# A change to a kernel

A Trainium2 kernel in raw Bass. Each change is traced through the code before it is run; then its result is given, and at the end why.

## The inputs

From the reference program:

~~~python
kernel_name = 'mk_flamingo_gated_d2_seqx_r4_a01b9a'
~~~

The reference program's inputs, by name, type and shape:

~~~text
x: float32 [4, 512, 256]
ctx_1024: float32 [4, 512, 256]
mask_BxS2_bf1: bool [4, 512]
mask_Bx1xSxS2_if1: int32 [4, 1, 512, 512]
g_xattn: float32 [2]
g_ffn: float32 [2]
L0_xattn_Wq: float32 [256, 256]
L0_xattn_bq: float32 [256]
L0_xattn_Wk: float32 [256, 256]
L0_xattn_bk: float32 [256]
L0_xattn_Wv: float32 [256, 256]
L0_xattn_bv: float32 [256]
L0_xattn_Wp: float32 [256, 256]
L0_xattn_bp: float32 [256]
L0_ffn_w1: float32 [1024, 256]
L0_ffn_b1: float32 [1024]
L0_ffn_w2: float32 [256, 1024]
L0_ffn_b2: float32 [256]
L1_xattn_W_q: float32 [256, 256]
L1_xattn_b_q: float32 [256]
L1_xattn_W_k: float32 [256, 256]
L1_xattn_b_k: float32 [256]
L1_xattn_W_v: float32 [256, 256]
L1_xattn_b_v: float32 [256]
L1_xattn_W_o: float32 [256, 256]
L1_xattn_b_o: float32 [256]
L1_ffn_w_router: float32 [8, 256]
L1_ffn_w1_stack: float32 [8, 256, 256]
L1_ffn_w2_stack: float32 [8, 256, 256]
L1_ffn_ws1: float32 [512, 256]
L1_ffn_ws2: float32 [256, 512]
~~~

## The kernel

This version passes the check below. Parts that the changes do not touch are left out, as marked.

~~~python
from contextlib import ExitStack
import numpy as np
import concourse.bass as bass
from concourse import mybir
F32 = mybir.dt.float32
BF16 = mybir.dt.bfloat16
I32 = mybir.dt.int32
U32 = mybir.dt.uint32
U16 = mybir.dt.uint16
U8 = mybir.dt.uint8
ALU = mybir.AluOpType
ACT = mybir.ActivationFunctionType
AX = mybir.AxisListType
P = 128
B, S, D = 4, 512, 256
HEADS, HD = 16, 16
NT = S // P
KT = D // P
HID = 1024
HT = HID // P
EXPERTS, EF, SF = 8, 256, 512
UNITS = EXPERTS + 1
EPS = 1e-5
# ... lines 24 to 39 stand in the diff
def unit_start(e):
# ... lines 41 to 77 stand in the diff
    with ctx:
        def sb(name, shape, dt=F32):
            return ctx.enter_context(nc.sbuf_tensor(name, shape, dt))
        def sem(name):
            return ctx.enter_context(nc.semaphore(name))
        x = sb("x_tok", [P, B * NT, D])
        big = sb("operands", [P, 2 * 2 * HEADS * S], BF16)
        q_op = big[:, 0:2 * HEADS * S].rearrange("p (s h n) -> p s h n", s=2, h=HEADS)
        k_op = big[:, 2 * HEADS * S:].rearrange("p (s h n) -> p s h n", s=2, h=HEADS)
        probs = sb("probs", [P, 2, 4, S])
        parts = sb("parts", [P, ITEMS, 3, S], BF16)
        ctx_k = sb("ctx_k", [P, KT, S])
        ctx_v = sb("ctx_v", [P, KT, S])
        xn = sb("xn", [P, NT, D])
        xnT = sb("xnT", [P, KT, S])
# ... lines 93 to 99 stand in the diff
        o_feat = sb("o_feat", [P, KT, S])
        w_att = sb("w_att", [P, 4, KT, D])
        bqk = sb("bqk", [P, 2, ITEMS])
        bv_bc = sb("bv_bc", [P, D])
# ... lines 104 to 107 left out
        ident = sb("ident", [P, P])
# ... lines 109 to 114 left out
        tok_gate = sb("tok_gate", [P, B * NT])
        mrow8 = sb("mrow8", [1, S], U8)
        mask_row = sb("mask_row", [1, S], BF16)
        stats = sb("stats", [P, NT, 6])
# ... lines 119 to 126 stand in the diff
        rot_tmp = m_stage[:, 0, :].bitcast(F32)
        m_on = sb("m_on", [P, NT, S], BF16)
        m_add_q = sb("m_add_q", [P, 2, NT, S], BF16)
        m_add_k = sb("m_add_k", [P, 3, NT, S], BF16)
        row_any = sb("row_any", [P, 2, NT])
        any_bc, any_big = tables[:, 0, :], tables[:, 1, :]
        junk = v_tmp[:, 0, :].bitcast(BF16)
        ps = ctx.enter_context(nc.psum_tensor("ps", [P, 8, S], F32))
        ST_BANK, MAX_BANK, PV_BANK, A_BANK, B_BANK = (0, 1, 2), (3, 4), 5, 6, 7
        x_in = [sem(f"x_in{n}") for n in range(B)]
        const_in = sem("const_in")
        w_in = sem("w_in")
        const_ok = sem("const_ok")
        gate_ok = sem("gate_ok")
        chain = sem("dve_chain")
        ln_done = sem("ln_done")
        a_filled, a_drained = sem("a_filled"), sem("a_drained")
        b_filled, b_drained = sem("b_filled"), sem("b_drained")
        ctxk_in, ctxv_in = sem("ctxk_in"), sem("ctxv_in")
# ... lines 146 to 152 stand in the diff
        max_filled, max_drained = sem("max_filled"), sem("max_drained")
        st_filled, exp_done = sem("st_filled"), sem("exp_done")
        pv_done, heads_out = sem("pv_done"), sem("heads_out")
        v_ready = sem("v_ready")
        m_split = sem("m_split")
        key_ok = sem("key_ok")
        x_upd = sem("x_upd")
        mstage_in = sem("mstage_in")
        m_stage_free = sem("m_stage_free")
        rows_in = sem("rows_in")
        out_done = sem("out_done")
        m_ready = sem("m_ready")
# ... lines 165 to 176 stand in the diff
            "ln", "t_filled", "t_drained", "u_filled", "u_drained", "h_ready", "d_filled", "d_drained",
            "w_in", "w_ok", "r_filled", "g_diff", "g_exp", "gate", "x_done")) for l in range(2)]
        FROM_ONE = {"pe": ("t_filled", "d_filled"), "act": ("t_drained", "u_drained"), "dve": ("d_drained", "gate")}
        def count_from_one(eng, who):
            for l in range(2):
                for k in FROM_ONE[who]:
                    eng.sem_inc(ff[l][k], 1)
        alpha_ok = sem("alpha_ok")
        w2_sums = sem("w2_sums")
        stood = sem("stood")
        chain0, chain1 = sem("dve_chain_ff0"), sem("dve_chain_ff1")
        U_BANK, D_BANK, T_BANK, R_BANK = (0, 1, 2, 3), (4, 5), 6, 7
# ... lines 189 to 195 left out
        w2_abs = fview[:, 12288:12288 + HT * D].rearrange("p (k n) -> p k n", k=HT)
# ... lines 197 to 206 left out
        top = sb("top", [P, NT, 8])
        top_i = sb("top_i", [P, NT, 8], U32)
        top_f = sb("top_f", [P, NT, 2])
        g_w = sb("g_w", [P, NT, 4])
# ... lines 211 to 217 stand in the diff
            def load(dst, src, s):
                sp.dma_start(dst, src).then_inc(s, 16)
            def load_weights(l):
                if l:
                    sp.wait_ge(b_drained, B_END[0])
                    sp.wait_ge(x_upd, 2 * B)
# ... lines 224 to 226 left out
                load(bv_bc[:, :], d[f"l{l}_bv"].partition_broadcast(P), w_in)
                load(bo_bc[:, :], d[f"l{l}_bo"].partition_broadcast(P), w_in)
            def load_ctx(dst, n, s):
                load(dst[:, :, :], d["ctxT"][n].rearrange("(k p) n -> p k n", p=P), s)
# ... lines 231 to 285 stand in the diff
                    sp.wait_ge(maskrow, g)
                load(mrow8[:, :], d["mask_row"][n:n + 1, :], mrow_in)
            load(x[:, 0:NT, :], d["x"][0].rearrange("(t p) n -> p t n", p=P), x_in[0])
            load(ident[:, :], d["ident"], const_in)
# ... lines 290 to 296 left out
            load_weights(0)
            ctx_k_load(0, 0)
            for n in range(1, B):
                load(x[:, n * NT:(n + 1) * NT, :], d["x"][n].rearrange("(t p) n -> p t n", p=P), x_in[n])
# ... lines 301 to 337 stand in the diff
                    load(w1_s, d["w1T"].rearrange("(k p) n -> p k n", p=P), w)
                    load(w1_n, d["w1"].rearrange("(k p) n -> p k n", p=P), w)
                    load(w2_s, d["w2T"].rearrange("(k p) n -> p k n", p=P), w)
                    load(b1_col[:, :], d["b1"], w)
# ... lines 342 to 348 left out
            with sp.Fori(0, B) as n:
                sp.wait_ge(ff[1]["d_drained"], 1 + n * 2 * UNITS + 2 * UNITS)
                sp.dma_start(out[bass.ds(n, 1), :, :].rearrange("a (t p) n -> p (a t) n", p=P),
                             x[:, bass.ds(n * NT, NT), :]).then_inc(out_done, 16)
# ... lines 353 to 359 stand in the diff
            pool.tensor_copy(ident_b[:, :], ident[:, :]).then_inc(const_ok, 1)
            def attention(l):
                for _, kind, n, k in plans[l]:
# ... lines 363 to 369 stand in the diff
                            pool.wait_ge(split_done, item)
                        pool.tensor_tensor(rest[:, :], src, parts[:, k, 0, :], ALU.subtract).then_inc(rest_done, 1)
                    if kind == "D":
                        pool.wait_ge(mid_done, item + 1)
                        pool.wait_ge(rest_done, item + 1)
                        pool.tensor_tensor(parts[:, k, 2, :], rest[:, :], parts[:, k, 1, :],
                                           ALU.subtract).then_inc(split_done, 1)
# ... lines 377 to 379 left out
            with pool.Fori(0, B) as n:
                for e in range(UNITS):
                    for t in range(unit_tiles(e)):
# ... lines 383 to 385 left out
                        pool.tensor_tensor(h, h, h, ALU.mult).then_inc(s["h_ready"], 1)
        @block.scalar
        def _(act):
# ... lines 389 to 391 left out
            def attention(l):
                for e in plans[l]:
# ... lines 394 to 404 left out
                    if kind == "STEP":
                        G = STEPS * g + k
# ... lines 407 to 473 left out
        def _(pe):
            def bank_a(e):
                if a_order[e] > 1:
                    pe.wait_ge(a_drained, a_order[e] - 1)
                return ps[:, A_BANK, :]
            def bank_b(e):
# ... lines 480 to 498 stand in the diff
                mm = pe.matmul(ps[:, ST_BANK[o % 3], :], k_op[0:ST_K, sl, h, kt * P:(kt + 1) * P],
                               q_op[0:ST_K, sl, h, :], start=True, stop=(l == 0))
                if l:
                    mm = pe.matmul(ps[:, ST_BANK[o % 3], :], ident_b[:, :], m_add_k[:, g % 3, kt, :],
                                   start=False, stop=True)
                mm.then_inc(st_filled, 1)
            def value_product(g, s):
                G, kt = STEPS * g + s, s % 4
                if s == 0:
                    pe.wait_ge(v_ready, g + 1)
                pe.wait_ge(exp_done, 4 * G + 4)
# ... lines 510 to 516 stand in the diff
                for e in plans[l]:
                    _, kind, n, k = e
                    g = batch(l, n)
                    if kind == "T":
                        bank = bank_a(e)
                        pe.wait_ge(ln_done, g + 1)
# ... lines 523 to 529 stand in the diff
                            mm = pe.matmul(bank, ones_b[:, :], m_on[:, t, :], start=(t == 0), stop=(t == NT - 1))
                        mm.then_inc(b_filled, 1)
                    if kind == "J":
# ... lines 533 to 542 stand in the diff
                        mm.then_inc(a_filled, 1)
                    if kind == "R":
                        bank = bank_b(e)
                        pe.wait_ge(a_drained, a_order[(l, "J", n, k)])
# ... lines 547 to 557 stand in the diff
                        for t in range(2):
                            tok = (2 * k + t) * P
                            for c in range(KT):
                                mm = pe.matmul(bank[:, t * D:(t + 1) * D], ctx_v[:, c, tok:tok + P],
# ... lines 562 to 582 stand in the diff
                        bank = bank_b(e)
                        pe.wait_ge(heads_out, 4 * g + k + 1)
                        for t in range(NT):
                            mm = pe.transpose(bank[:, t * P:(t + 1) * P], o_heads[:, k % 2, t * P:(t + 1) * P],
                                              ident[:, :])
                        mm.then_inc(b_filled, 1)
                    if kind == "OF":
                        bank = bank_a(e)
                        pe.wait_ge(b_drained, b_order[(l, "OT", n, 3)])
                        for t in range(NT):
                            mm = pe.transpose(bank[:, t * P:(t + 1) * P], o_tok[:, t, k * P:(k + 1) * P], ident[:, :])
                        mm.then_inc(a_filled, 1)
                    if kind == "OP":
                        bank = bank_b(e)
                        pe.wait_ge(a_drained, a_order[(l, "OF", n, 1)])
# ... lines 598 to 616 left out
            def up0(n):
                s = ff[0]
                pe.wait_ge(s["t_drained"], 1 + n * KT + KT)
                for t in range(HT):
                    pe.wait_ge(s["u_drained"], 1 + n * HT + max(0, t - 3))
                    for c in range(KT):
                        mm = pe.matmul(ps[:, U_BANK[t % 4], :], w1_s[:, c, t * P:(t + 1) * P], xnT[:, c, :],
                                       start=(c == 0), stop=(c == KT - 1))
                    mm.then_inc(s["u_filled"], 1)
            def down0(n):
                s = ff[0]
                pe.wait_ge(s["u_drained"], 1 + n * HT + HT)
                for half in range(2):
                    pe.wait_ge(s["d_drained"], 1 + n * 2)
                    for t in range(2):
                        tok = (2 * half + t) * P
                        for c in range(HT):
                            mm = pe.matmul(ps[:, D_BANK[half], t * D:(t + 1) * D], hid[:, c, tok:tok + P],
                                           w2_s[:, c, :], start=(c == 0), stop=(c == HT - 1))
# ... lines 636 to 648 stand in the diff
            pe.wait_ge(alpha_ok, 2)
            with pe.Fori(0, B - 1) as n:
                up0(n)
                tokens(s, n + 1)
# ... lines 653 to 655 left out
            pe.wait_ge(s["u_drained"], 1 + HT * B)
            pe.wait_ge(s["d_drained"], 1 + 2 * B)
            pe.wait_ge(s["t_drained"], 1 + KT * B)
# ... lines 659 to 661 left out
            def route(n):
                pe.wait_ge(s["t_drained"], 1 + n * KT + KT)
# ... lines 664 to 704 left out
        def _(dve):
            links = [0]
            def link(ins):
                links[0] += 1
                ins.then_inc(chain, 1)
                dve.wait_ge(chain, links[0])
# ... lines 711 to 734 left out
            def attention(l):
                for e in plans[l]:
                    _, kind, n, k = e
                    g = batch(l, n)
                    item = ITEMS * g + k
                    if kind == "LN":
                        if l == 0:
                            dve.wait_ge(x_in[n], 16)
                        else:
                            dve.wait_ge(ff[0]["x_done"], 2 * n + 2)
                        if n:
                            dve.wait_ge(a_filled, a_order[(l, "T", n - 1, 1)])
                        elif l:
# ... lines 748 to 754 stand in the diff
                            dve.wait_ge(rest_done, item)
                        dve.tensor_tensor(rot_tmp, ps[:, B_BANK, :], sin_t, ALU.mult).then_inc(b_drained, 1)
                        link(dve.tensor_tensor(rotated[:, :], f[:, k, :], cos_t, ALU.mult))
# ... lines 758 to 808 stand in the diff
                            dve.wait_ge(v_ready, g + 1)
                        else:
                            link(last)
                    if kind == "OT":
                        dve.wait_ge(b_filled, b_order[e])
                        if g and k == 0:
                            pl, pn = divmod(g - 1, B)
                            dve.wait_ge(a_filled, a_order[(pl, "OF", pn, 1)])
                        heads = ps[:, B_BANK, :].rearrange("p (t j c) -> p t j c", t=NT, j=4)
                        link(dve.reciprocal(rec[:, :, :].unsqueeze(3), heads[:, :, :, HD:HD + 1]))
                        dve.tensor_tensor(o_tok[:, :, 64 * k:64 * k + 64].rearrange("p t (j c) -> p t j c", j=4),
                                          heads[:, :, :, 0:HD], rec[:, :, :].unsqueeze(3).to_broadcast([P, NT, 4, HD]),
                                          ALU.mult).then_inc(b_drained, 1)
                    if kind == "OP":
                        dve.wait_ge(b_filled, b_order[e])
                        dve.tensor_tensor(upd[:, :, :], ps[:, B_BANK, :].rearrange("p (t n) -> p t n", t=2),
                                          bo_bc[:, :].unsqueeze(1).to_broadcast([P, 2, D]), ALU.add).then_inc(b_drained, 1)
                        dve.wait_ge(b_drained, b_order[e])
                        for t in range(2):
                            r = n * NT + 2 * k + t
                            gt = tok_gate[:, r:r + 1] if l == 0 else tanhg[:, 1:2]
                            last = dve.scalar_tensor_tensor(x[:, r, :], upd[:, t, :], gt, x[:, r, :], ALU.mult, ALU.add)
                        last.then_inc(x_upd, 1)
                        dve.wait_ge(x_upd, 2 * g + k + 1)
# ... lines 833 to 871 stand in the diff
                    dve.tensor_reduce(to, bank, AX.X, ALU.max).then_inc(max_drained, 1)
                else:
                    dve.wait_ge(max_drained, o)
                    dve.tensor_tensor_reduce(junk, bank, m_add_q[:, (g - B) % 2, qt, :], 1.0, LOWEST,
# ... lines 876 to 882 stand in the diff
            attention(0)
            def ff_norm(s, l, n, count):
                dve.wait_ge(x_upd, n * 2 + 2 + 2 * B * l)
                dve.wait_ge(s["t_filled"], 1 + n * KT)
                layer_norm(x[:, bass.ds(n * NT, NT), :], count).then_inc(s["ln"], 1)
            s = ff[0]
            dve.wait_ge(a_filled, A_END[0])
# ... lines 890 to 892 left out
            dve.tensor_scalar(alpha1[:, :], alpha1[:, :], 1.0 / D, None, ALU.mult).then_inc(alpha_ok, 1)
            dve.wait_ge(w2_sums, 1)
            dve.tensor_scalar(alpha2[:, :], ps[:, D_BANK[0], 0:D], 1.0 / HID, None, ALU.mult).then_inc(alpha_ok, 1)
# ... lines 896 to 975 left out
    rot = np.zeros((P, P), np.float32)
# ... lines 977 to 986 left out
def kernel(x, ctx_1024, mask_BxS2_bf1, mask_Bx1xSxS2_if1, g_xattn, g_ffn,
# ... lines 988 to 993 left out
    A = np.asarray
    key_mask = A(mask_BxS2_bf1).view(np.uint8)
    pair_mask = A(mask_Bx1xSxS2_if1)[:, 0]
    arrays = {
        "x": A(x), "ctxT": A(ctx_1024).transpose(0, 2, 1), "g_xattn": A(g_xattn), "g_ffn": A(g_ffn),
# ... lines 999 to 1008 stand in the diff
        "we2T": A(L1_ffn_w2_stack).transpose(0, 2, 1), "ws1T": A(L1_ffn_ws1).T, "ws2T": A(L1_ffn_ws2).T,
        **tables_of_shape(),
    }
# ... lines 1012 to 1019 left out
~~~

## The check

Each version is built for the chip and then run in the instruction-level simulator with its race detector on. The run must end, and the outputs must be finite and agree with the reference within bounds. A version can fail by a data race, a semaphore race, a deadlock, NaN or inf, wrong values, a read of memory that it has not written, or a refusal by the build. The simulator fills memory that was never written with NaN and refuses most reads of bytes that still belong to an earlier tile.

## Change 1, to the kernel above

~~~diff
--- before.py
+++ after.py
@@ -24,16 +24,17 @@
 BIG = 1e30
 LOWEST = -3e38
 SCALE = HD ** -0.5
-VW = 32
+VW = HD + 1
 PARTS = 6 * HD
 MAX_K = PARTS + 1
 ST_K = MAX_K + 3
 Q_PART = [0, 1, 2, 0, 1, 0]
 K_PART = [0, 0, 0, 1, 1, 2]
 ITEMS = 4
-READS = 2 * (3 + 6) + 1
+FILLS = (6 + 6 + 1, 6 + 6)
 CONSTS = 8
 LN_LINKS, GATE_LINKS = 21, 20
+LAG = 6
 STEPS = 16
 def unit_tiles(e):
     return (SF if e == 0 else EF) // P
@@ -41,37 +42,51 @@
     return sum(unit_tiles(j) for j in range(e))
 TILES = unit_start(UNITS)
 def plan_layer(masked):
-    def prep_at(n, s):
-        rot = not masked
-        table = {
-            0: [("LN", 0)], 2: [("T", 0), ("T", 1)] + ([("C", 0)] if masked else []),
-            3: [("J", 0)], 4: [("J", 1)] + ([("R", 0)] if rot else []),
-            5: [("H", 0)], 6: [("J", 2), ("D", 0)] + ([("R", 1)] if rot else []),
-            7: [("H", 1)], 8: [("J", 3), ("D", 1)] + ([("R", 2)] if rot else []),
-            9: [("H", 2)], 10: [("D", 2)] + ([("R", 3)] if rot else []),
-            11: [("H", 3)], 13: [("D", 3)],
-        }
-        return [(kind, n, k) for kind, k in table.get(s, [])] if n < B else []
-    plan = []
-    for s in range(STEPS):
-        plan += prep_at(0, s)
-    for s in range(STEPS):
-        plan += [("MAX", 0, s)] + prep_at(1, s)
-    plan.append(("M", 0, 0))
-    for n in range(B):
-        plan += [("V", n, 0), ("V", n, 1)]
-        for s in range(STEPS):
-            plan.append(("STEP", n, s))
-            if s and s % 4 == 0:
-                plan.append(("E", n, s // 4 - 1))
-            if s > 4 and s % 4 == 1:
-                plan.append(("OT", n, s // 4 - 1))
-            plan += prep_at(n + 2, s)
-        plan.append(("PV", n, STEPS - 1))
-        plan.append(("E", n, 3))
-        if n + 1 < B:
-            plan.append(("M", n + 1, 0))
-        plan += [("OT", n, 3), ("OF", n, 0), ("OF", n, 1), ("OP", n, 0), ("OP", n, 1)]
+    rot = not masked
+    prep = {2: [("LN", 0)], 3: [("T", 0), ("T", 1)], 4: [("J", 0)], 5: [("J", 1)], 6: [("H", 0)],
+            7: [("D", 0), ("H", 1)], 8: [("D", 1)], 9: [("J", 2)], 10: [("J", 3)],
+            11: [("H", 2)], 12: [("D", 2), ("H", 3)], 13: [("D", 3)]}
+    if rot:
+        for at, k in ((5, 0), (6, 1), (10, 2), (11, 3)):
+            prep[at] = [("R", k)] + prep[at] if at in (6, 11) else prep[at] + [("R", k)]
+        prep[6] = [("H", 0), ("R", 1)]
+        prep[11] = [("H", 2), ("R", 3)]
+    else:
+        for at, k in ((8, 0), (10, 1), (11, 2), (12, 3)):
+            prep[at] = prep.get(at, []) + [("C", k)]
+        prep[12] = [("C", 3)]
+        prep[13] = [("C", 4), ("H", 2)]
+        prep[14] = [("D", 2), ("H", 3)]
+        prep[15] = [("D", 3)]
+        prep[11] = [("C", 2)]
+    plan = [(kind, 0, k) for v in sorted(prep) for kind, k in prep[v]]
+    plan += [("F", 0, 0), ("F", 0, 1), ("V", 0, 0), ("V", 0, 1)]
+    for q in range(-LAG, B * STEPS + 5):
+        if q < 0:
+            plan.append(("MAX", 0, q + LAG))
+        elif q < B * STEPS:
+            plan.append(("STEP", q // STEPS, q % STEPS))
+        if q == B * STEPS:
+            plan.append(("PV", B - 1, STEPS - 1))
+        done = q + LAG - 1
+        if 0 <= done < B * STEPS and done % 4 == 3:
+            plan.append(("M", done // STEPS, done % STEPS // 4))
+        if q >= 4 and q % 4 == 0 and q <= B * STEPS:
+            plan.append(("E", (q - 1) // STEPS, (q - 1) % STEPS // 4))
+        if q >= 5 and q % 4 == 1 and q <= B * STEPS + 1:
+            plan.append(("OT", (q - 2) // STEPS, (q - 2) % STEPS // 4))
+        n, s = q // STEPS, q % STEPS
+        if n >= 1:
+            plan += {2: [("OF", n - 1, 0), ("OF", n - 1, 1)], 3: [("OP", n - 1, 0)], 4: [("OP", n - 1, 1)]}.get(s, [])
+        if n + 1 < B and q >= 0 and s in (13, 14):
+            plan.append(("V", n + 1, s - 13))
+        if 0 <= q and n + 2 < B:
+            plan += [(kind, n + 2, k) for kind, k in prep.get(s, [])]
+        plan += [(kind, 1, k) for kind, k in prep.get(q + 8, [])]
+        if n >= 1 and n + 1 < B and s in (0, 2):
+            plan.append(("F", n + 1, s // 2))
+        if q in (8, 9):
+            plan.append(("F", 1, q - 8))
     return plan
 def bass_flamingo(nc, d, out):
     ctx = ExitStack()
@@ -93,7 +108,7 @@
         f = sb("f", [P, ITEMS, S])
         rotated = sb("rotated", [P, S])
         rest = sb("rest", [P, S])
-        values = sb("values", [P, NT, HEADS, VW])
+        values = sb("values", [P, 2, NT, HEADS, VW])
         v_tmp = sb("v_tmp", [P, 2, D])
         o_tok = sb("o_tok", [P, NT, D])
         o_heads = sb("o_heads", [P, 2, S])
@@ -119,8 +134,8 @@
         mv = sb("mv", [P, NT, 2])
         nw = sb("nw", [P, 4, NT])
         max_q = sb("max_q", [P, HEADS * NT])
-        m_rest = sb("m_rest", [HEADS * NT, 2, P])
-        m_parts = sb("m_parts", [HEADS * NT, 3, P], BF16)
+        m_rest = sb("m_rest", [4 * NT, 2, P])
+        m_parts = sb("m_parts", [4 * NT, 2, 3, P], BF16)
         rec = sb("rec", [P, NT, 4])
         upd = v_tmp
         m_stage = sb("m_stage", [P, 2, S], I32)
@@ -146,7 +161,7 @@
         hi_done, mid_done = sem("hi_done"), sem("mid_done")
         rest_done, split_done = sem("rest_done"), sem("split_done")
         spill = [sem(f"spill{i}") for i in range(ITEMS)]
-        slot_in = [sem(f"slot_in{i}") for i in range(2)]
+        slot_in = [[sem(f"slot_in{i}{h}") for h in range(2)] for i in range(2)]
         maxrow_in = [sem(f"maxrow_in{i}") for i in range(2)]
         maskrow = sem("maskrow")
         mrow_in = sem("mrow_in")
@@ -165,12 +180,12 @@
         plans = [[(l, *e) for e in plan_layer(masked=l == 1)] for l in range(2)]
         plan = plans[0] + plans[1]
         a_order = {e: j + 1 for j, e in enumerate(e for e in plan if e[1] in ("T", "J", "OF"))}
-        b_order = {e: j + 1 for j, e in enumerate(e for e in plan if e[1] in ("R", "V", "M", "OT", "OP", "C"))}
+        b_order = {e: j + 1 for j, e in enumerate(e for e in plan if e[1] in ("R", "V", "M", "OT", "OP") or e[1:4:2] == ("C", 4))}
         A_END, B_END = [], []
         for l in range(2):
             A_END.append(max(v for e, v in a_order.items() if e[0] == l))
             B_END.append(max(v for e, v in b_order.items() if e[0] == l))
-        scratch = nc.dram_tensor("qk_parts", [2 * B * ITEMS, 8, 3, HD, S], BF16, kind="Internal").ap()
+        scratch = nc.dram_tensor("qk_parts", [2 * B * ITEMS, 8, HD, 3, S], BF16, kind="Internal").ap()
         def batch(l, n):
             return l * B + n
         ff = [dict((k, sem(f"ff{l}_{k}")) for k in (
@@ -211,7 +226,7 @@
         hot = sb("hot", [P, 2, EXPERTS])
         gate = sb("gate", [P, NT, UNITS])
         iota_e = sb("iota_e", [P, EXPERTS])
-        ones_f = sb("ones_f", [P, P])
+        ones_f = sb("ones_f", [P, HEADS])
         block = ctx.enter_context(nc.Block())
         @block.sync
         def _(sp):
@@ -231,55 +246,45 @@
             def ctx_k_load(l, n):
                 if batch(l, n):
                     pl, pn = divmod(batch(l, n) - 1, B)
-                    sp.wait_ge(a_filled, a_order[(pl, "J", pn, 3)])
+                    sp.wait_ge(a_filled, a_order[(pl, "J", pn, 1)])
                 load_ctx(ctx_k, n, ctxk_in)
             def ctx_v_load(l, n):
                 if batch(l, n):
                     pl, pn = divmod(batch(l, n) - 1, B)
                     sp.wait_ge(b_filled, b_order[(pl, "V", pn, 1)])
                 load_ctx(ctx_v, n, ctxv_in)
-            def mask_loads(n):
-                for j in range(4):
-                    if n or j:
-                        sp.wait_ge(m_stage_free, 4 * n + j)
-                    src = d["mask_q"] if j < 2 else d["mask_k"]
-                    h = j % 2
-                    load(m_stage[:, :, :], src[n].rearrange("(t p) k -> p t k", p=P)[:, 2 * h:2 * h + 2, :],
-                         mstage_in)
-            def spill_parts(l, n):
-                g = batch(l, n)
-                for it in range(ITEMS):
-                    sp.wait_ge(split_done, ITEMS * g + it + 1)
-                    sp.wait_ge(mid_done, ITEMS * g + it + 1)
-                    for j in range(3):
-                        load(scratch[ITEMS * g + it, :, j, :, :], parts[:, it, j, :], spill[it])
-            def fill_slot(l, n):
-                g = batch(l, n)
+            def mask_load(n, j):
+                if n or j:
+                    sp.wait_ge(m_stage_free, 4 * n + j)
+                else:
+                    sp.wait_ge(b_drained, B_END[0])
+                src = d["mask_q"] if j < 2 else d["mask_k"]
+                h = j % 2
+                load(m_stage[:, :, :], src[n].rearrange("(t p) k -> p t k", p=P)[:, 2 * h:2 * h + 2, :], mstage_in)
+            def spill_parts(g, k):
+                sp.wait_ge(split_done, ITEMS * g + k + 1)
+                load(scratch[ITEMS * g + k].rearrange("h d j n -> (h d) j n"), parts[:, k, :, :], spill[k])
+            def fill_slot(g, half):
                 sl = g % 2
                 if g >= 2:
                     sp.wait_ge(st_filled, 64 * (g - 1))
-                sp.wait_ge(maskrow, g + 1)
-                load(k_op[PARTS:PARTS + 1, sl, :, :], mask_row[:, :].unsqueeze(1).to_broadcast([1, HEADS, S]), slot_in[sl])
-                for it in range(ITEMS):
-                    sp.wait_ge(spill[it], 48 * (g + 1))
-                    src, h0 = scratch[ITEMS * g + it], 8 * (it % 2)
-                    if it < 2:
-                        r0 = 0
-                        for k in (3, 2, 1):
-                            load(q_op[r0:r0 + k * HD, sl, h0:h0 + 8, :],
-                                 src[:, 0:k, :, :].rearrange("h j d n -> (j d) h n"), slot_in[sl])
-                            r0 += k * HD
-                    else:
-                        for b, j in enumerate(K_PART):
-                            load(k_op[b * HD:(b + 1) * HD, sl, h0:h0 + 8, :],
-                                 src[:, j, :, :].rearrange("h d n -> d h n"), slot_in[sl])
-            def fill_max_rows(l, n):
-                g = batch(l, n)
-                sp.wait_ge(m_split, g + 1)
+                arrives = slot_in[sl][half]
+                if half == 0:
+                    sp.wait_ge(maskrow, g + 1)
+                    load(k_op[PARTS:PARTS + 1, sl, :, :], mask_row[:, :].unsqueeze(1).to_broadcast([1, HEADS, S]), arrives)
+                for item, operand, order in ((half, k_op, K_PART), (2 + half, q_op, Q_PART)):
+                    sp.wait_ge(spill[item], 16 * (g + 1))
+                    src = scratch[ITEMS * g + item]
+                    for b, j in enumerate(order):
+                        load(operand[b * HD:(b + 1) * HD, sl, 8 * half:8 * half + 8, :],
+                             src[:, :, j, :].rearrange("h d n -> d h n"), arrives)
+            def fill_max_rows(g, gg):
+                mg = 4 * g + gg
+                sp.wait_ge(m_split, mg + 1)
                 for j in range(3):
                     r = MAX_K + j
-                    load(q_op[r:r + 1, g % 2, :, :].rearrange("p h (t n) -> p (h t) n", n=P), m_parts[:, j, :],
-                         maxrow_in[g % 2])
+                    load(q_op[r:r + 1, g % 2, 4 * gg:4 * gg + 4, :].rearrange("p h (t n) -> p (h t) n", n=P),
+                         m_parts[:, mg % 2, j, :], maxrow_in[mg % 2])
             def row_mask(l, n):
                 g = batch(l, n)
                 if g:
@@ -301,37 +306,28 @@
             for l in range(2):
                 if l:
                     load_weights(1)
-                    ctx_k_load(1, 0)
-                row_mask(l, 0)
-                ctx_v_load(l, 0)
-                if l:
-                    mask_loads(0)
-                    sp.wait_ge(ff[0]["d_filled"], 1 + 2 * B)
+                    mask_load(0, 0)
+                    sp.wait_ge(ff[0]["x_done"], 2 * B)
                 load(q_op[PARTS:MAX_K, :, :, :].bitcast(U16), d["ones_row"][0:1], rows_in)
                 load(k_op[PARTS:ST_K, :, :, :].bitcast(U16), d["ones_row"], rows_in)
                 sp.wait_ge(rows_in, 32 * (l + 1))
-                spill_parts(l, 0)
-                fill_slot(l, 0)
-                ctx_k_load(l, 1)
-                if l:
-                    mask_loads(1)
-                row_mask(l, 1)
-                spill_parts(l, 1)
-                fill_slot(l, 1)
-                fill_max_rows(l, 0)
-                for n in range(B):
-                    if n + 1 < B:
+                ctx_v_load(l, 0)
+                for _, kind, n, k in plans[l]:
+                    g = batch(l, n)
+                    if kind == "LN":
+                        if g:
+                            ctx_k_load(l, n)
+                        row_mask(l, n)
+                    if kind == "C" and k < 4 and (k < 3 or n + 1 < B):
+                        mask_load(n + (k == 3), (k + 1) % 4)
+                    if kind == "D":
+                        spill_parts(g, k)
+                    if kind == "F":
+                        fill_slot(g, k)
+                    if kind == "M":
+                        fill_max_rows(g, k)
+                    if kind == "V" and k == 1 and n + 1 < B:
                         ctx_v_load(l, n + 1)
-                    if n + 2 < B:
-                        ctx_k_load(l, n + 2)
-                        if l:
-                            mask_loads(n + 2)
-                        row_mask(l, n + 2)
-                        spill_parts(l, n + 2)
-                    if n + 1 < B:
-                        fill_max_rows(l, n + 1)
-                    if n + 2 < B:
-                        fill_slot(l, n + 2)
                 sp.wait_ge(st_filled, 64 * B * (l + 1))
                 w = ff[l]["w_in"]
                 if l == 0:
@@ -353,7 +349,6 @@
             sp.wait_ge(out_done, 16 * B)
         @block.gpsimd
         def _(pool):
-            pool.memset(values[:, :, :, :], 0.0).then_inc(const_ok, 1)
             pool.memset(ones_b[:, :], 1.0).then_inc(const_ok, 1)
             pool.memset(ones_f[:, :], 1.0).then_inc(const_ok, 1)
             pool.wait_ge(const_in, 16 * CONSTS)
@@ -363,7 +358,7 @@
                     g = batch(l, n)
                     item = ITEMS * g + k
                     if kind == "H":
-                        src = f[:, k, :] if l == 1 and k >= 2 else rotated[:, :]
+                        src = f[:, k, :] if l == 1 and k < 2 else rotated[:, :]
                         pool.wait_ge(hi_done, item + 1)
                         if item:
                             pool.wait_ge(mid_done, item)
@@ -480,19 +475,21 @@
                 if b_order[e] > 1:
                     pe.wait_ge(b_drained, b_order[e] - 1)
                 return ps[:, B_BANK, :]
-            def max_scores(g, s, qt):
+            def max_scores(l, q, qt):
+                g, s = l * B + q // STEPS, q % STEPS
                 o, sl = 64 * g + 4 * s + qt, g % 2
-                if s == 0 and qt == 0:
-                    pe.wait_ge(slot_in[sl], 16 * READS * (g // 2 + 1))
+                if s % 8 == 0 and qt == 0:
+                    pe.wait_ge(slot_in[sl][s // 8], 16 * FILLS[s // 8] * (g // 2 + 1))
                 if o >= 2:
                     pe.wait_ge(max_drained, o - 1)
                 pe.matmul(ps[:, MAX_BANK[o % 2], :], q_op[0:MAX_K, sl, s, qt * P:(qt + 1) * P],
                           k_op[0:MAX_K, sl, s, :], start=True, stop=True).then_inc(max_filled, 1)
             def scores(l, g, s, j):
                 o, sl, h, kt = 64 * g + 4 * s + j, g % 2, 4 * (s // 4) + j, s % 4
-                if s == 0 and j == 0:
-                    pe.wait_ge(maxrow_in[sl], 48 * (g // 2 + 1))
-                    if l:
+                if kt == 0 and j == 0:
+                    mg = 4 * g + s // 4
+                    pe.wait_ge(maxrow_in[mg % 2], 48 * (mg // 2 + 1))
+                    if l and s == 0:
                         pe.wait_ge(m_ready, g - B + 1)
                 if o >= 3:
                     pe.wait_ge(exp_done, o - 2)
@@ -510,7 +507,7 @@
                 if kt == 0 and G:
                     pe.wait_ge(heads_out, G // 4)
                 for j in range(4):
-                    mm = pe.matmul(ps[32 * j:32 * j + VW, PV_BANK, :], values[:, kt, 4 * (s // 4) + j, :],
+                    mm = pe.matmul(ps[32 * j:32 * j + VW, PV_BANK, :], values[:, g % 2, kt, 4 * (s // 4) + j, :],
                                    probs[:, G % 2, j, :], start=(kt == 0), stop=(kt == 3))
                 mm.then_inc(pv_done, 1)
             def attention(l):
@@ -523,7 +520,7 @@
                         for t in range(NT):
                             mm = pe.transpose(bank[:, t * P:(t + 1) * P], xn[:, t, k * P:(k + 1) * P], ident[:, :])
                         mm.then_inc(a_filled, 1)
-                    if kind == "C":
+                    if kind == "C" and k == 4:
                         bank = bank_b(e)
                         pe.wait_ge(m_stage_free, 4 * n + 4)
                         for t in range(NT):
@@ -533,10 +530,10 @@
                         bank = bank_a(e)
                         if k == 0:
                             pe.wait_ge(w_in, 16 * 7 * (l + 1))
+                            pe.wait_ge(ctxk_in, 16 * (g + 1))
+                        if k == 2:
                             pe.wait_ge(a_drained, a_order[(l, "T", n, 1)])
-                        if k == 2:
-                            pe.wait_ge(ctxk_in, 16 * (g + 1))
-                        src, w, ft = (xnT if k < 2 else ctx_k), k // 2, k % 2
+                        src, w, ft = (xnT if k >= 2 else ctx_k), 1 - k // 2, k % 2
                         for c in range(KT):
                             mm = pe.matmul(bank, w_att[:, w, c, ft * P:(ft + 1) * P], src[:, c, :],
                                            start=(c == 0), stop=(c == KT - 1))
@@ -547,11 +544,11 @@
                         pe.matmul(bank, rot_m[:, :], f[:, k, :], start=True, stop=True).then_inc(b_filled, 1)
                     if kind == "MAX":
                         for qt in range(NT):
-                            max_scores(g, k, qt)
+                            max_scores(l, k, qt)
                     if kind == "M":
                         bank = bank_b(e)
-                        pe.wait_ge(max_drained, 64 * (g + 1))
-                        pe.transpose(bank[0:HEADS * NT, 0:P], max_q[:, :], ident[:, :]).then_inc(b_filled, 1)
+                        pe.wait_ge(max_drained, 64 * g + 16 * (k + 1))
+                        pe.transpose(bank[0:4 * NT, 0:P], max_q[:, 16 * k:16 * k + 16], ident[:, :]).then_inc(b_filled, 1)
                     if kind == "V":
                         bank = bank_b(e)
                         pe.wait_ge(ctxv_in, 16 * (g + 1))
@@ -562,21 +559,23 @@
                                                w_att[:, 2, c, :], start=(c == 0), stop=(c == KT - 1))
                         mm.then_inc(b_filled, 1)
                     if kind == "STEP":
-                        ahead = n + 1 < B
+                        q = STEPS * n + k
+                        ahead = q + LAG
+                        has_max = ahead < B * STEPS
                         scores(l, g, k, 0)
                         scores(l, g, k, 1)
-                        if ahead:
-                            max_scores(g + 1, k, 0)
+                        if has_max:
+                            max_scores(l, ahead, 0)
                         scores(l, g, k, 2)
-                        if ahead:
-                            max_scores(g + 1, k, 1)
-                        if k:
-                            value_product(g, k - 1)
-                        if ahead:
-                            max_scores(g + 1, k, 2)
+                        if has_max:
+                            max_scores(l, ahead, 1)
+                        if q:
+                            value_product(l * B + (q - 1) // STEPS, (q - 1) % STEPS)
+                        if has_max:
+                            max_scores(l, ahead, 2)
                         scores(l, g, k, 3)
-                        if ahead:
-                            max_scores(g + 1, k, 3)
+                        if has_max:
+                            max_scores(l, ahead, 3)
                     if kind == "PV":
                         value_product(g, k)
                     if kind == "OT":
@@ -636,13 +635,13 @@
                     mm.then_inc(s["d_filled"], 1)
             count_from_one(pe, "pe")
             pe.wait_ge(const_in, 16 * CONSTS)
-            pe.wait_ge(const_ok, 4)
+            pe.wait_ge(const_ok, 3)
             attention(0)
             leave_attention(0)
             s = ff[0]
             pe.wait_ge(s["w_ok"], 1)
             for c in range(HT):
-                mm = pe.matmul(ps[:, D_BANK[0], 0:D], ones_f[:, :], w2_abs[:, c, :], start=(c == 0), stop=(c == HT - 1))
+                mm = pe.matmul(ps[:, D_BANK[0], 0:D], ones_f[:, 0:1].to_broadcast([P, P]), w2_abs[:, c, :], start=(c == 0), stop=(c == HT - 1))
             mm.then_inc(w2_sums, 1)
             tokens(s, 0)
             pe.wait_ge(s["w_ok"], 3)
@@ -748,7 +747,7 @@
                             dve.wait_ge(ff[0]["t_filled"], 1 + KT * B)
                         layer_norm(x[:, n * NT:(n + 1) * NT, :], link).then_inc(ln_done, 1)
                     if kind == "C":
-                        mask_batch(e, n)
+                        mask_piece(e, n, k)
                     if kind == "R":
                         dve.wait_ge(b_filled, b_order[e])
                         if item:
@@ -758,51 +757,53 @@
                         dve.wait_ge(b_drained, b_order[e])
                         link(dve.tensor_tensor(rotated[:, :], rotated[:, :], rot_tmp, ALU.add))
                     if kind == "H":
-                        if k == 0:
-                            key_mask_row(l, g)
                         dve.wait_ge(a_drained, a_order[(l, "J", n, k)])
                         if g:
-                            dve.wait_ge(spill[k], 48 * g)
-                        if l and k < 2:
+                            dve.wait_ge(spill[k], 16 * g)
+                        if l and k >= 2:
                             dve.wait_ge(rest_done, item)
                             link(dve.tensor_tensor(rotated[:, :], f[:, k, :], any_bc, ALU.mult))
-                        src = f[:, k, :] if l and k >= 2 else rotated[:, :]
+                        src = f[:, k, :] if l and k < 2 else rotated[:, :]
                         dve.tensor_copy(parts[:, k, 0, :], src).then_inc(hi_done, 1)
                     if kind == "D":
                         dve.wait_ge(rest_done, item + 1)
                         dve.tensor_copy(parts[:, k, 1, :], rest[:, :]).then_inc(mid_done, 1)
+                        if k == ITEMS - 1:
+                            key_mask_row(l, g)
                     if kind == "MAX":
                         for qt in range(NT):
-                            row_max(l, g, k, qt)
-                    if kind == "STEP" and n + 1 < B:
+                            row_max(l, k, qt)
+                    if kind == "STEP" and STEPS * n + k + LAG < B * STEPS:
                         for qt in range(NT):
-                            row_max(l, g + 1, k, qt)
+                            row_max(l, STEPS * n + k + LAG, qt)
                     if kind == "M":
+                        mg = 4 * g + k
                         dve.wait_ge(b_filled, b_order[e])
-                        if g:
-                            dve.wait_ge(maxrow_in[(g - 1) % 2], 48 * ((g - 1) // 2 + 1))
-                        dve.tensor_scalar(m_rest[:, 0, :], ps[0:HEADS * NT, B_BANK, 0:P], -1.0, None,
+                        if mg >= 2:
+                            dve.wait_ge(maxrow_in[mg % 2], 48 * (mg // 2))
+                        dve.tensor_scalar(m_rest[:, 0, :], ps[0:4 * NT, B_BANK, 0:P], -1.0, None,
                                           ALU.mult).then_inc(b_drained, 1)
                         dve.wait_ge(b_drained, b_order[e])
-                        link(dve.tensor_copy(m_parts[:, 0, :], m_rest[:, 0, :]))
-                        link(dve.tensor_tensor(m_rest[:, 1, :], m_rest[:, 0, :], m_parts[:, 0, :], ALU.subtract))
-                        link(dve.tensor_copy(m_parts[:, 1, :], m_rest[:, 1, :]))
-                        dve.tensor_tensor(m_parts[:, 2, :], m_rest[:, 1, :], m_parts[:, 1, :],
+                        part = m_parts[:, mg % 2, :, :]
+                        link(dve.tensor_copy(part[:, 0, :], m_rest[:, 0, :]))
+                        link(dve.tensor_tensor(m_rest[:, 1, :], m_rest[:, 0, :], part[:, 0, :], ALU.subtract))
+                        link(dve.tensor_copy(part[:, 1, :], m_rest[:, 1, :]))
+                        dve.tensor_tensor(part[:, 2, :], m_rest[:, 1, :], part[:, 1, :],
                                           ALU.subtract).then_inc(m_split, 1)
-                        dve.wait_ge(m_split, g + 1)
+                        dve.wait_ge(m_split, mg + 1)
                     if kind == "V":
                         dve.wait_ge(b_filled, b_order[e])
-                        if g and k == 0:
-                            dve.wait_ge(pv_done, STEPS * g)
+                        if g >= 2 and k == 0:
+                            dve.wait_ge(pv_done, STEPS * (g - 1))
                         dve.tensor_tensor(v_tmp[:, :, :], ps[:, B_BANK, :].rearrange("p (t n) -> p t n", t=2),
                                           bv_bc[:, :].unsqueeze(1).to_broadcast([P, 2, D]), ALU.add).then_inc(b_drained, 1)
                         dve.wait_ge(b_drained, b_order[e])
                         for t in range(2):
                             tile = 2 * k + t
                             on = key_on[:, n * NT + tile:n * NT + tile + 1] if l == 0 else 1.0
-                            dve.tensor_scalar(values[:, tile, :, 0:HD], v_tmp[:, t, :].rearrange("p (h c) -> p h c", h=HEADS),
+                            dve.tensor_scalar(values[:, g % 2, tile, :, 0:HD], v_tmp[:, t, :].rearrange("p (h c) -> p h c", h=HEADS),
                                               on, None, ALU.mult)
-                            last = dve.tensor_scalar(values[:, tile, :, HD:HD + 1], ones_f[:, 0:HEADS].unsqueeze(2),
+                            last = dve.tensor_scalar(values[:, g % 2, tile, :, HD:HD + 1], ones_f[:, 0:HEADS].unsqueeze(2),
                                                      on, None, ALU.mult)
                         if k:
                             last.then_inc(v_ready, 1)
@@ -833,39 +834,40 @@
             def key_mask_row(l, g):
                 dve.wait_ge(mrow_in, 16 * (g + 1))
                 if g:
-                    dve.wait_ge(slot_in[(g - 1) % 2], 16 * READS * ((g - 1) // 2 + 1))
+                    dve.wait_ge(slot_in[(g - 1) % 2][0], 16 * FILLS[0] * ((g - 1) // 2 + 1))
                 ops = (-1.0, BIG, ALU.add, ALU.mult) if l == 0 else (0.0, None, ALU.mult)
                 dve.tensor_scalar(mask_row[:, :], mrow8[:, :], *ops).then_inc(maskrow, 1)
-            def mask_batch(e, n):
-                for h in range(2):
-                    dve.wait_ge(mstage_in, 16 * (4 * n + h + 1))
+            def mask_piece(e, n, k):
+                if k < 4:
+                    h = k % 2
+                    dve.wait_ge(mstage_in, 16 * (4 * n + k + 1))
+                    if k == 0 and n:
+                        dve.wait_ge(m_ready, n)
                     dve.tensor_scalar(m_on[:, 2 * h:2 * h + 2, :], m_stage[:, :, :], 0.0, None,
                                       ALU.not_equal).then_inc(m_stage_free, 1)
-                dve.wait_ge(m_stage_free, 4 * n + 2)
-                link(dve.tensor_reduce(row_any[:, 0, :], m_on[:, :, :], AX.X, ALU.max))
-                link(dve.tensor_scalar(row_any[:, 1, :], row_any[:, 0, :], BIG, None, ALU.mult))
-                for t in range(NT):
-                    last = dve.tensor_scalar(m_add_q[:, n % 2, t, :], m_on[:, t, :], -1.0, row_any[:, 1, t:t + 1],
-                                             ALU.add, ALU.mult)
-                link(last)
-                for h in range(2):
-                    dve.wait_ge(mstage_in, 16 * (4 * n + 2 + h + 1))
-                    last = dve.tensor_scalar(m_on[:, 2 * h:2 * h + 2, :], m_stage[:, :, :], 0.0, None,
-                                             ALU.not_equal).then_inc(m_stage_free, 1)
-                dve.wait_ge(m_stage_free, 4 * n + 4)
-                dve.wait_ge(b_filled, b_order[e])
-                dve.tensor_scalar(any_bc, ps[:, B_BANK, :], 1.0, None, ALU.min).then_inc(b_drained, 1)
-                dve.wait_ge(b_drained, b_order[e])
-                link(dve.tensor_scalar(any_big, any_bc, BIG, None, ALU.mult))
-                for t in range(NT):
-                    last = dve.scalar_tensor_tensor(m_add_k[:, (B + n) % 3, t, :], m_on[:, t, :], -1.0, any_big,
-                                                    ALU.add, ALU.mult)
-                last.then_inc(m_ready, 1)
-            def row_max(l, g, h, qt):
+                if k == 1:
+                    dve.wait_ge(m_stage_free, 4 * n + 2)
+                    link(dve.tensor_reduce(row_any[:, 0, :], m_on[:, :, :], AX.X, ALU.max))
+                    link(dve.tensor_scalar(row_any[:, 1, :], row_any[:, 0, :], BIG, None, ALU.mult))
+                    for t in range(NT):
+                        last = dve.tensor_scalar(m_add_q[:, n % 2, t, :], m_on[:, t, :], -1.0, row_any[:, 1, t:t + 1],
+                                                 ALU.add, ALU.mult)
+                    link(last)
+                if k == 4:
+                    dve.wait_ge(b_filled, b_order[e])
+                    dve.tensor_scalar(any_bc, ps[:, B_BANK, :], 1.0, None, ALU.min).then_inc(b_drained, 1)
+                    dve.wait_ge(b_drained, b_order[e])
+                    link(dve.tensor_scalar(any_big, any_bc, BIG, None, ALU.mult))
+                    for t in range(NT):
+                        last = dve.scalar_tensor_tensor(m_add_k[:, (B + n) % 3, t, :], m_on[:, t, :], -1.0, any_big,
+                                                        ALU.add, ALU.mult)
+                    last.then_inc(m_ready, 1)
+            def row_max(l, q, qt):
+                g, h = l * B + q // STEPS, q % STEPS
                 o = 64 * g + 4 * h + qt
-                if h == 0 and qt == 0 and g:
+                if h % 4 == 0 and qt == 0 and g:
                     pl, pn = divmod(g - 1, B)
-                    dve.wait_ge(b_filled, b_order[(pl, "M", pn, 0)])
+                    dve.wait_ge(b_filled, b_order[(pl, "M", pn, h // 4)])
                 dve.wait_ge(max_filled, o + 1)
                 to, bank = max_q[:, 4 * h + qt:4 * h + qt + 1], ps[:, MAX_BANK[o % 2], :]
                 if l == 0:
@@ -876,7 +878,8 @@
                                              ALU.add, ALU.max, to).then_inc(max_drained, 1)
             count_from_one(dve, "dve")
             dve.wait_ge(const_in, 16 * CONSTS)
-            dve.wait_ge(const_ok, 4)
+            dve.wait_ge(const_ok, 3)
+            link(dve.memset(ps[:, PV_BANK, :], 0.0))
             link(dve.tensor_copy(key_on[:, :], km8[:, :]))
             dve.wait_ge(gate_ok, 1)
             link(dve.tensor_scalar(tok_gate[:, :], key_on[:, :], tanhg[:, 0:1], None, ALU.mult))
@@ -999,10 +1002,10 @@
         "mask_col": key_mask.reshape(B * NT, P).T, "mask_row": key_mask,
         "mask_q": pair_mask, "mask_k": pair_mask.transpose(0, 2, 1),
         "l0_wq": A(L0_xattn_Wq).T, "l0_wk": A(L0_xattn_Wk).T, "l0_wv": A(L0_xattn_Wv).T, "l0_wo": A(L0_xattn_Wp).T,
-        "l0_bqk": np.concatenate([A(L0_xattn_bq).reshape(KT, P), A(L0_xattn_bk).reshape(KT, P)]).T,
+        "l0_bqk": np.concatenate([A(L0_xattn_bk).reshape(KT, P), A(L0_xattn_bq).reshape(KT, P)]).T,
         "l0_bv": A(L0_xattn_bv), "l0_bo": A(L0_xattn_bp),
         "l1_wq": A(L1_xattn_W_q), "l1_wk": A(L1_xattn_W_k), "l1_wv": A(L1_xattn_W_v), "l1_wo": A(L1_xattn_W_o),
-        "l1_bqk": np.concatenate([A(L1_xattn_b_q).reshape(KT, P), A(L1_xattn_b_k).reshape(KT, P)]).T,
+        "l1_bqk": np.concatenate([A(L1_xattn_b_k).reshape(KT, P), A(L1_xattn_b_q).reshape(KT, P)]).T,
         "l1_bv": A(L1_xattn_b_v), "l1_bo": A(L1_xattn_b_o),
         "w1": A(L0_ffn_w1), "w1T": A(L0_ffn_w1).T, "b1": A(L0_ffn_b1).reshape(HT, P).T, "w2T": A(L0_ffn_w2).T, "b2": A(L0_ffn_b2),
         "w_router": A(L1_ffn_w_router).T, "we1T": A(L1_ffn_w1_stack).transpose(0, 2, 1),
~~~

### Trace

1. The diff, hunk by hunk:
   - VW becomes 17, READS becomes FILLS = (13, 12), and LAG = 6 is added.
   - `plan_layer` is rewritten as one software pipeline.
   - `values` gets two slots. `m_rest` and `m_parts` shrink to 16 rows, and `m_parts` is doubled.
   - `slot_in` is split by half. `b_order` keeps only C piece 4. `scratch` is re-laid, and `ones_f` becomes [P, 16].
   - SP now walks the plan: LN loads, C mask pieces, D spills, F fills, M rows.
   - The pool memset of `values` is dropped and const_ok goes from 4 to 3. `H` source rules swap.
   - PE: J order is swapped (K first), M covers 16 columns, and max scores run 6 steps ahead.
   - DVE: `mask_piece` replaces `mask_batch`, `key_mask_row` moves to D with k == 3, row_max follows the lag, and PV_BANK is cleared.
   - Host: bqk is reordered.

2. Const counts. Pool's increments are now `ones_b`, `ones_f` and `ident_b`, which makes 3. PE and DVE wait for 3. ACT's opening lines are left out, so nothing is claimed about them.

3. Does VW = 17 leave unwritten PSUM rows for the head drain? `link(dve.memset(ps[:, PV_BANK, :], 0.0))` writes all 128 partitions, and the first PV matmul comes after `v_ready`, a later DVE increment. Bank 5 is D_BANK[1] in the feed-forward; whatever that leaves there, `heads[:, :, :, 0:HD]` and column HD never read columns 17 to 31 of a head. The memset settles the unwritten rows; those slices keep the leftovers out of the output.

4. Fill counts. Half 0 issues 1 mask row + 6 + 6 = 13 loads and half 1 issues 12. PE waits `16 * FILLS[s // 8] * (g // 2 + 1)`. For g = 2 in half 0 that is 416 = 2 × 13 × 16. The full total is awaited, as a DMA semaphore requires.

5. Spills. One DMA per item adds 16 and the wait is `16 * (g + 1)`. `split_done` for item k implies that pool had waited `mid_done` item + 1 first, so all three parts are ready. Both scratch views agree on h d j n.

6. The operand swap. Items 0 and 1 use `ctx_k` with w = 1, items 2 and 3 use `xnT` with w = 0, and the host puts bk first. K_PART goes with `half` and Q_PART with `2 + half`. DVE and pool both use `f` for l == 1 and k < 2. The meanings agree.

7. Max rows. `m_parts[mg % 2]` is reused at mg >= 2 after `maxrow_in[mg % 2] >= 48 * (mg // 2)`. For mg = 2 that is 48, which is three loads. PE waits `48 * (mg // 2 + 1)`. These match.

8. The plan, layer 0. Batch 1's prep is placed by `prep.get(q + 8, [])`, and batch 2's by `prep.get(s, [])` from q = 0. Inside one q, batch 2 is appended first.
   - q = 2: b2 LN; b1 J3, R2.
   - q = 3: b2 T0, T1; b1 H2, R3.
   - q = 4: b2 J0; b1 D2, H3.
   - q = 5: b2 J1, R0; b1 D3.
   - q = 6: b2 H0, R1.

   Batch 1 ends at key 13 (q = 5), before b2's first H. R0 of b2 has item 8 and waits `rest_done` 8, given by b1's H3 at q = 4. Pool's H0 of b2 needs `mid_done` 8 and `split_done` 8, both done by q = 5. Layer 0 keeps its item order.

9. SP in layer 0 at b2's LN. `row_mask` has `sp.wait_ge(maskrow, g)` with g = 2, so SP stands until `key_mask_row` of batch 1 at D3, q = 5. Does anything up to q = 5 need SP? M(0, 1) falls at q = 2, as (2 + 5) % 4 == 3, and is appended before the prep, so step 4's rows are out. `ctx_k_load` precedes `row_mask`, so b2's J0 has its data. The first-use spill waits of b1 ask 16, given by batch 0. Layer 0 survives the stall.

10. The plan, layer 1 (masked). Prep keys: 8 [D0's successor D1, C0], 9 J2, 10 [J3, C1], 11 C2, 12 C3, 13 [C4, H2], 14 [D2, H3], 15 D3. Batch 1 therefore runs to q = 7, while batch 2 starts its LN at q = 2:
   - q = 2: b2 LN; b1 J3, C1.
   - q = 3: b2 T0, T1; b1 C2.
   - q = 5: b2 J1; b1 C4, H2.
   - q = 6: b2 H0; b1 D2, H3.
   - q = 7: b2 D0, H1; b1 D3.

11. SP at q = 2 of layer 1. Batch 2 has g = 6, so `row_mask` waits `maskrow` 6. The sixth increment comes from `key_mask_row(l, 5)`, called at b1's D with k == 3, q = 7. SP's next event is b1's C1, where `mask_load(n + (k == 3), (k + 1) % 4)` would load piece 2 of batch 1. That load sits behind the stalled wait.

12. DVE meanwhile. At C1 it needs piece 1, loaded at C0 (q = 0), so it passes. At C2 (q = 3) `mask_piece` executes `dve.wait_ge(mstage_in, 16 * (4 * n + k + 1))` = 16 × 7 = 112. Loads issued so far in layer 1 are 4 for batch 0 and pieces 0 and 1 of batch 1, 6 × 16 = 96. The seventh needs SP, SP needs `maskrow` 6, and that is on DVE's own queue beyond C2. Each waits for the other.

13. Could another line raise either semaphore? `maskrow` is incremented only in `key_mask_row` and `mstage_in` only by `mask_load`, among the printed lines. No escape appears, and no timing matters.

14. A second cycle lies in pool. At q = 6 pool reaches b2's H0, item 24, ahead of b1's D2. It waits `split_done` 24, but pool's own D2 and D3 of batch 1 come later on that same queue; the count stands at 22. Even without step 12 pool would block itself.

15. Remaining places. `m_add_q[n % 2]` for n + 2 is rewritten at q = 16n + 10, after the last row_max of batch n at q = 16n + 9. `values[g % 2]` waits `pv_done` for batch g − 2. Both fit.

16. Ranking: layer 0 should run through. Layer 1 then stops for certain at SP's `maskrow` wait against DVE's `mstage_in` wait, with the pool cycle behind it. The forecast is a deadlock on every schedule.

Verdict before the run: it deadlocks (chance of passing: 3 in 100).

### Result

The version deadlocked.

~~~text
DeadlockException: Deadlock detected!
simulate(): machine quiescent with 15 timeline(s) still parked — deadlock:
  Core 0: DVE waits for SP, SP waits for DVE.
  The program has branches, so an instruction said to be still to come may never run.
  Core 0: DVE is stuck at I-9251 (TensorScalarPtr, kernel.py:846): mstage_in (Sem142) is 96 and must be >= 112. SP I-415 (DMACopy, kernel.py:234) would add 16, but comes 1 instruction after I-413, where SP is stuck; 9 more instructions would add to it.
  Core 0: SP is stuck at I-413 (DMACopy, kernel.py:234): maskrow (Sem130) is 5 and must be >= 6. DVE I-9355 (TensorScalarPtr, kernel.py:839) would add 1, but comes 79 instructions after I-9251, where DVE is stuck; 2 more instructions would add to it.
  Core 0: PL is stuck at I-808 (EventSemaphore, just before kernel.py:366): hi_done (Sem116) is 22 and must be >= 23. DVE I-9297 (TensorCopy,
~~~

## Trying a fix

Steps 10 to 12 found this cycle. DVE's `mstage_in` 96 against 112 is batch 1's C2; SP's `maskrow` 5 against 6 is batch 2's `row_mask`. Batch 1's masked preparation must end before batch 2's LN, which also removes step 14's cycle. The last message line is cut.

~~~diff
--- before.py
+++ after.py
@@ -62,4 +62,6 @@
     plan = [(kind, 0, k) for v in sorted(prep) for kind, k in prep[v]]
     plan += [("F", 0, 0), ("F", 0, 1), ("V", 0, 0), ("V", 0, 1)]
+    early = 8 if rot else 14
+    plan += [(kind, 1, k) for v in sorted(prep) if v < early - LAG for kind, k in prep[v]]
     for q in range(-LAG, B * STEPS + 5):
         if q < 0:
@@ -83,5 +85,5 @@
         if 0 <= q and n + 2 < B:
             plan += [(kind, n + 2, k) for kind, k in prep.get(s, [])]
-        plan += [(kind, 1, k) for kind, k in prep.get(q + 8, [])]
+        plan += [(kind, 1, k) for kind, k in prep.get(q + early, [])]
         if n >= 1 and n + 1 < B and s in (0, 2):
             plan.append(("F", n + 1, s // 2))
~~~

In layer 1, keys 2 to 7 of batch 1 now precede the loop and keys 8 to 15 fall at q = -6 to 1, so `maskrow` 6 is planned before batch 2's LN at q = 2. Items 20 to 23 precede item 24. Layer 0 keeps its plan. The risk is a later fault in layer 1, which has not yet run past this point, or a wait in ACT's left-out lines; in layer 1 the printed waits all look back in plan order. Chance of passing: 80 in 100.

The patched version failed with a data race.

~~~text
RaceCondition: Single-core race (core 0)
WRITE(v_tmp) without proper synchronization with prior op WRITE(v_tmp) which is DVE instruction #1264, but this WRITE is only synchronized with DVE instructions through #1263.
Prior Instruction I-9671 : DVE TENSOR_TENSOR_REDUCE_ADD_MAX wait:S[max_drained]>=359 out=[dt.bfloat16@v_tmp_set:[[1024, 128], [1, 512]], dt.float32@max_q_set+39:[[64, 128], [1, 1]]] in=[dt.float32@ps_set+2048:[[4096, 128], [1, 512]], dt.bfloat16@m_add_q_set+3584:[[4096, 128], [1, 512]], -300000000000000000000000000000000000000, 1] isa_opcode=174 verify=True op_name=TENSOR_TENSOR_REDUCE_ADD_MAX rd1_en=True subdim=0 shape=CustomDveShape.TTSS imm2=0.0 row=1 perf_max=0 stateful=False 
[cut]
~~~

### A second try, on top of the first

The first fault is gone: the run passes both cycles, and a race that they hid shows. In the printed part, the prior write is the `row_max` that waits `max_drained` 359, so o = 359: g = 5, h = 9, qt = 3. It writes `junk`, which is `v_tmp[:, 0, :]`. The change's LAG = 6 puts it in STEP at q = 19, and `plan_layer` places OP of batch 0 right behind. That OP writes `upd`, also `v_tmp`, after waiting only for `b_filled`; the message ends before naming this second write. OP k = 1 at s = 4 has the same gap. V at s = 13 and 14 has a link in OT or M between. OP needs the last issued `max_drained` count before its write; LN and T do not touch `v_tmp`.

~~~diff
--- before.py
+++ after.py
@@ -825,4 +825,5 @@
                     if kind == "OP":
                         dve.wait_ge(b_filled, b_order[e])
+                        dve.wait_ge(max_drained, last_max[0])
                         dve.tensor_tensor(upd[:, :, :], ps[:, B_BANK, :].rearrange("p (t n) -> p t n", t=2),
                                           bo_bc[:, :].unsqueeze(1).to_broadcast([P, 2, D]), ALU.add).then_inc(b_drained, 1)
@@ -865,7 +866,9 @@
                                                         ALU.add, ALU.mult)
                     last.then_inc(m_ready, 1)
+            last_max = [0]
             def row_max(l, q, qt):
                 g, h = l * B + q // STEPS, q % STEPS
                 o = 64 * g + 4 * h + qt
+                last_max[0] = o + 1
                 if h % 4 == 0 and qt == 0 and g:
                     pl, pn = divmod(g - 1, B)
~~~

At the reported place the wait asks for 360, the count after o = 359, so that write of `junk` has ended before `upd` is written. Every such count comes from `row_max` instructions already issued on DVE's own queue, so no cycle arises, and for the last batch it is 512. The way back is covered, since OP ends with its `x_upd` wait. Later batches repeat this pattern; a further race in layer 1's tail or wrong values remain possible. Chance of passing: 82 in 100.

The patched version passed the check.

The pass confirms that both faults are cured; the patched version was not run on a chip. Step 14's pool cycle was not tested alone. That `LN` does not touch `v_tmp`, as the second try says, rests on the body of `layer_norm`, which is left out above. The patch gives up part of layer 1's overlap: batch 1's keys 2 to 7 now precede the `MAX` events. In layer 0 the wait on `last_max[0]` is more order than needed, since `junk` is not written there.

"Batch 1's masked preparation must end before batch 2's LN" is too strong: moving batch 2's `row_mask` behind batch 1's `D3` would break the SP–DVE cycle.

## Why change 1 failed

The deciding rule comes from the code and the message: each engine's queue is in order, so a wait holds back everything behind it. Before the change, `prep_at(1, s)` ran in the `MAX` loop and `prep_at(n + 2, s)` in the `STEP` loop, so no two batches' preparations overlapped.

The race has its own rule: queue order alone does not complete an earlier DVE write. A wait on that write's count, or on that of a later DVE compute instruction, or an explicit drain, has to come before `v_tmp` is written again. Before the change, `OP` stood behind `("OT", n, 3)`, whose `link(dve.reciprocal(...))` waited behind the last `row_max`; The new place of `OP`, right behind a later `STEP` and its `row_max`, removed that.

The hung kernel would hang on a chip too: the Trainium skill's hang-debugging page lists an unsatisfiable set of semaphore waits as a cause of hangs.

The trace in hindsight. The forecast was right. Steps 11 and 12 decided it, and the message's `hi_done` 22 puts the run in layer 1, settling steps 8 and 9 about layer 0.

Step 14's second fault was not reached: Pool was parked at `hi_done` 23, batch 1's `H2`. Without the first cycle, Pool at batch 2's `H0` would be held by `mid_done` 24, printed ahead of the `split_done` wait. DVE's batch 2 `D0`, which sits ahead of batch 1's `D3`, would supply it, but needs `rest_done` 25 (not run). The `split_done` wait stands under the same `if item:` and would hold Pool next. The patched version lacks this fault: batch 1's `D3` is at q = 1, before batch 2's `H0` at q = 6.

Step 15 looked at `m_add_q` and `values` as remaining places, but not at `v_tmp`, which `junk` and `upd` share. The race there showed once the deadlock was gone.

To carry over. When one plan list drives several in-order queues and two batches' preparation overlap, walk each queue through the overlap: where a wait attached to the newer batch's early event needs an increment that a later event of the older batch gives, that later event must not itself depend on anything behind the wait. In layer 0 SP's wait for `maskrow` 2 also looks ahead, to batch 1's `D3`, and does no harm, because nothing up to `D3` needs what stands behind it on SP. Do it separately for each plan variant, since here the masked layer's longer table deadlocked and the other did not. When the plan moves an event, check the aliases of its buffers too: a wait that stood between two writes in the old order may be gone.
